# A change to a kernel

A Trainium2 kernel in raw Bass. Each change is traced through the code before it is run; then its result is given, and at the end why.

## The inputs

From the reference program:

~~~python
kernel_name = 'mk_seq_preln_d2_jaxref_r8_a732f0'
~~~

The reference program's inputs, by name, type and shape:

~~~text
L0_attn_resid_pre: float32 [2, 512, 256]
L0_attn_W_Q: float32 [16, 256, 128]
L0_attn_W_K: float32 [16, 256, 128]
L0_attn_W_V: float32 [16, 256, 128]
L0_attn_W_O: float32 [16, 128, 256]
L0_attn_b_Q: float32 [16, 128]
L0_attn_b_K: float32 [16, 128]
L0_attn_b_V: float32 [16, 128]
L0_attn_b_O: float32 [256]
L0_ffn_gate_weight: float32 [16, 256]
L0_ffn_expert_bias: float32 [16]
L0_ffn_gate_proj: float32 [16, 128, 256]
L0_ffn_up_proj: float32 [16, 128, 256]
L0_ffn_down_proj: float32 [16, 256, 128]
L0_ffn_shared_gate: float32 [128, 256]
L0_ffn_shared_up: float32 [128, 256]
L0_ffn_shared_down: float32 [256, 128]
L1_attn_q_w: float32 [256, 256]
L1_attn_k_w: float32 [256, 256]
L1_attn_v_w: float32 [256, 256]
L1_attn_q_b: float32 [256]
L1_attn_k_b: float32 [256]
L1_attn_v_b: float32 [256]
L1_attn_out_w: float32 [256, 256]
L1_attn_out_b: float32 [256]
L1_ffn_gate_w: float32 [16, 256]
L1_ffn_expert_bias: float32 [16]
L1_ffn_w_gate: float32 [16, 128, 256]
L1_ffn_w_up: float32 [16, 128, 256]
L1_ffn_w_down: float32 [16, 256, 128]
L1_ffn_sw_gate: float32 [128, 256]
L1_ffn_sw_up: float32 [128, 256]
L1_ffn_sw_down: float32 [256, 128]
~~~

## The kernel

This version passes the check below. Parts that the changes do not touch are left out, as marked.

~~~python
import itertools
from contextlib import ExitStack
import numpy as np
import concourse.bass as bass
from concourse import mybir
ALU = mybir.AluOpType
ACT = mybir.ActivationFunctionType
AX = mybir.AxisListType
F32 = mybir.dt.float32
F32R = mybir.dt.float32r
BF16 = mybir.dt.bfloat16
P = 128
B, S, D = 2, 512, 256
T = B * S
NT = T // P
QT = S // P
DC = D // P
# ... lines 18 to 22 left out
E, I = 16, 128
# ... lines 24 to 29 left out
H1, DH1 = 16, 16
# ... lines 31 to 43 left out
def build_program(nc, a, out):
    es = ExitStack()
    with es:
        sems = {}
        def sem(name):
            if name not in sems:
                sems[name] = es.enter_context(nc.semaphore(name))
            return sems[name]
        cursor = [(nc.sbuf_base + 31) // 32 * 32]
        def sb(name, shape, dt=F32):
            t = nc.alloc_sbuf_tensor_at(name, shape, dt, offset=cursor[0])
            size = int(np.prod(shape[1:])) * (2 if dt == BF16 else 4)
            cursor[0] += (size + 31) // 32 * 32
            return t
# ... lines 58 to 62 left out
        xT_lo = sb("xT_lo", [P, DC, T], F32R)
# ... lines 64 to 74 left out
        region = cursor[0]
# ... lines 76 to 79 left out
        wqk = [sb(f"wqk_{p}", [P, 2, DC, DH0], F32R) for p in ("hi", "lo")]
        wv_raw = sb("wv_raw", [P, DC, DH0])
        wv = [sb(f"wv_{p}", [P, 2, DC, 2, DH0], F32R) for p in ("hi", "lo")]
        wo_raw = sb("wo_raw", [P, D])
        wo = [sb(f"wo_{p}", [P, D], F32R) for p in ("hi", "lo")]
# ... lines 85 to 99 left out
        z0 = [sb(f"z0_{p}", [P, S], F32R) for p in ("hi", "lo")]
        l0_end = cursor[0]
        def ffn_large(r, f):
            r.ew = [sb(f"ew{f}_{p}", [P, EW_SLOTS, 3 * D], F32R) for p in ("hi", "lo")]
# ... lines 104 to 107 left out
            r.hid = [sb(f"hid{f}_{p}", [P, 2, S], F32R) for p in ("hi", "lo")]
        def ffn_small(r):
            r.gw = [sb(f"gw_{p}", [P, DC, E], F32R) for p in ("hi", "lo")]
# ... lines 111 to 129 left out
            r.wrec = sb("wrec", [P, QT])
            r.cw = sb("cw", [P, 2, QT, E])
            r.cwT = sb("cwT", [E, S])
            r.sexp = sb("sexp", [E, S])
# ... lines 134 to 147 stand in the diff
        ffn_large(ff[1], 1)
        assert cursor[0] <= early1_end
        cursor[0] = early1_end
        qs = sb("qs", [P, 6, S], F32R)
        ks = sb("ks", [P, 6, S], F32R)
        nm1 = sb("nm1", [P, 2, 4 * QT])
        nm_s = sb("nm_s", [P, 2, 8 * QT], F32R)
# ... lines 155 to 161 stand in the diff
        bv_rows = sb("bv_rows", [P, H0 * DH0])
# ... lines 163 to 168 stand in the diff
        zst = sb("zst", [P, 2, S])
        znT = sb("znT", [P, QT, 2, 4 * DH1])
        zc = sb("zc", [P, B * DC, S])
        e1 = sb("e1", [P, 2 * QT, S])
        assert cursor[0] <= late_end
        ps = es.enter_context(nc.psum_tensor("ps", [P, 8, BANK], F32))
        cw_dram = [nc.dram_tensor(f"cw_dram{k}", (E, T), F32).ap() for k in range(2)]
# ... lines 176 to 178 left out
        def wait(eng, name, value):
            if not known(value) or value > 0:
                eng.wait_ge(sem(name), value)
        def valid(n, count):
            return not known(n) or 0 <= n < count
        def ln_stats(dve, k, h):
# ... lines 185 to 195 left out
            dve.tensor_scalar(vareps[:, tiles.start:tiles.stop], meanvar[:, tiles.start:tiles.stop, 1], LN_EPS, None,
                              ALU.add).then_inc(sem("ln_var"), 1)
        def ln_xn(dve, k, h):
            dve.wait_ge(sem("ln_rstd"), 2 * k + h + 1)
            for t in range(h * QT, (h + 1) * QT):
                dve.tensor_scalar(xn[:, t, :], x[:, t, :], meanvar[:, t, 0:1], rstd[:, t:t + 1],
                                  ALU.subtract, ALU.mult).then_inc(sem("xn"), 1)
# ... lines 203 to 207 left out
        def ln_low(dve, k, h):
            for c in range(DC):
                g = DC * h + c
                dve.wait_ge(sem("xT_hi"), 2 * DC * k + g + 1)
                dve.tensor_tensor(xT_lo[:, c, h * S:(h + 1) * S], ps[:, ln_bank(k, h, c), :],
                                  fp(xT_hi[:, c, h * S:(h + 1) * S]), ALU.subtract).then_inc(sem("xT_lo"), 1)
# ... lines 214 to 221 left out
        def ln_pe(pe, k, halves=(0, 1)):
            if k == 0:
                pe.wait_ge(sem("ident"), 16)
            for h in halves:
                for c in range(DC):
                    pe.wait_ge(sem("xn"), k * NT + QT * (h + 1))
                    if (k, h) in RING_T:
                        bank_wait(pe, "xT", DC * (2 * k + h) + c)
# ... lines 230 to 240 left out
        SPOT = {3: (4, 0), 2: (3, 0), 0: (3, 3 * P), 1: (2, 0)}
        TSPOT = {0: (7, 0), 1: (3, P), 3: (3, 0), 2: (4, 2 * P)}
# ... lines 243 to 249 left out
        def a0_pe(pe, i):
# ... lines 251 to 261 left out
            if valid(i + 1, N0):
                n = i + 1
                wait(pe, "q_rot", 2 * n + 2)
                for qi in QORDER:
# ... lines 266 to 268 left out
                    bank, col = SPOT[qi]
# ... lines 270 to 285 left out
            if valid(i, N0):
# ... lines 287 to 289 left out
                for g, js in enumerate(TGROUP):
                    if g:
                        wait(pe, "sgn", of_tile(min(n + 2, N0) if known(n) else n + 2, (0, 3)[g - 1]))
                    for j in js:
                        bank, col = TSPOT[j]
# ... lines 295 to 324 left out
        def a0_act(act, i):
            if valid(i + 2, N0):
                n = i + 2
                for t in range(2):
                    wait(act, "q_ps", of_pair(n + 1, t))
                    wait(act, "q_sin", of_pair(n, t))
                    act.activation(q_in[:, t, :], ps[:, 5 + t, :], ACT.Identity,
                                   bias=bqkv0[:, t, bass.ds(n, 1)]).then_inc(sem("q_ev"), 1)
# ... lines 333 to 337 left out
            if valid(i + 1, N0):
                n = i + 1
                for qi in QORDER:
# ... lines 341 to 344 left out
                    bank, col = SPOT[qi]
# ... lines 346 to 349 left out
            if valid(i, N0):
                n = i
                wait(act, "pv", n)
                for g, js in enumerate(TGROUP):
                    wait(act, "wT_ps", of_group(n + 1, g))
                    for j in js:
                        bank, col = TSPOT[j]
# ... lines 357 to 366 left out
            if valid(i + 1, N0):
                n = i + 1
                for qi in QORDER:
                    wait(act, "nmax", of_tile(n + 1, qi))
                    wait(act, "w", of_tile(n, qi))
                    act.activation(ex[:, qi, ROW[qi]], sabs[:, qi, ROW[qi]], ACT.Exp,
                                   bias=nmax[:, qi:qi + 1]).then_inc(sem("ex"), 1)
# ... lines 374 to 386 left out
        def v_rows(dve, i):
            if valid(pair_head(i), N0):
                n = pair_head(i)
                col = (n % H0 if known(n) else n - batch[0] * H0) * DH0
# ... lines 391 to 394 left out
                dve.tensor_tensor(v0[:, slot_of(2 - odd()), 2 * odd():2 * odd() + 2, :],
                                  ps[:, 2, :].rearrange("p (t d) -> p t d", t=2),
                                  bv_rows[:, bass.ds(col, 2 * DH0)].unsqueeze(1).broadcast_to([P, 2, 2 * DH0]),
                                  ALU.add).then_inc(sem("v0"), 1)
        def a0_dve(dve, i):
            if valid(i + 2, N0):
                n = i + 2
                for t in range(2):
                    wait(dve, "q_ev", of_pair(n + 1, t))
                    dve.scalar_tensor_tensor(out=ps[:, 5 + t, :], in0=ps[:, 5 + t, :], scalar=bqkv0[:, t, bass.ds(n, 1)],
                                             in1=cos0[:, :], op0=ALU.add, op1=ALU.mult).then_inc(sem("q_cos"), 1)
                for t in range(2):
# ... lines 407 to 409 left out
                    dve.tensor_tensor(q_rot[:, par(2), t, :], ps[:, 5 + t, :], q_sin[:, t, :], ALU.add).then_inc(sem("q_rot"), 1)
# ... lines 411 to 425 left out
            if valid(i + 1, N0):
                n = i + 1
                wait(dve, "den", 4 * n + 4)
                dve.tensor_scalar(dene[:, :], den[:, :], 1e-6, None, ALU.add).then_inc(sem("dene"), 1)
# ... lines 430 to 435 left out
            if valid(i + 1, N0):
# ... lines 437 to 439 left out
                for qi in QORDER:
                    dve.scalar_tensor_tensor(out=w[:, qi, ROW[qi]], in0=ex[:, qi, ROW[qi]], scalar=rden[:, qi:qi + 1],
                                             in1=sgn[:, par(1), qi, ROW[qi]], op0=ALU.mult, op1=ALU.mult).then_inc(sem("w"), 1)
# ... lines 443 to 450 left out
        def a0_pool(pool, i):
# ... lines 452 to 455 left out
            if valid(i + 2, N0):
                n = i + 2
                for t in range(2):
                    wait(pool, f"swap{t}", 32 * (n + 1))
                    wait(pool, "q_rot", of_pair(n, t))
                    pool.tensor_tensor(q_sin[:, t, :], q_sw[:, t, :], sin0[:, :], ALU.mult).then_inc(sem("q_sin"), 1)
# ... lines 462 to 486 left out
        def a0_sp(sp, i):
# ... lines 488 to 493 left out
            if valid(i + 2, N0):
                n = i + 2
                for t in range(2):
                    wait(sp, "q_ev", of_pair(n + 1, t))
                    for o in range(2):
                        sp.dma_start(q_sw[o:P:2, t, :], q_in[1 - o:P:2, t, :]).then_inc(sem(f"swap{t}"), 16)
# ... lines 500 to 526 left out
        def a0_steps(eng, step, at=None, i=-4):
# ... lines 528 to 552 left out
        def a0_at_pool(pool, i):
            if i == -3:
                pool.wait_ge(sem("tab0"), 80)
            if H0 - 5 <= i < H0 - 1:
# ... lines 557 to 559 left out
                pool.tensor_tensor(x[:, t:t + 2, :], x[:, t:t + 2, :],
                                   bo_row[:, 0, :].unsqueeze(1).broadcast_to([P, 2, D]), ALU.add).then_inc(sem("x_bo0"), 1)
# ... lines 562 to 621 left out
                pe.wait_ge(sem("xT_lo"), 2 * DC)
# ... lines 623 to 782 left out
        def logits(pe, f, h):
            pe.wait_ge(sem("xT_lo"), DC * (2 * (2 * f + 1) + h + 1))
            if h == 0:
                wait_f(pe, f, "gw_lo", 1)
            if (f, h) == (1, 0):
                bank_wait(pe, "logits", 0)
# ... lines 789 to 793 left out
        def score_turn(pe, f, h):
            wait_f(pe, f, "score_e", h + 1)
            if (f, h) == (1, 0):
                bank_wait(pe, "scoreT", 0)
# ... lines 798 to 800 left out
        def cw_turn(pe, f, h):
# ... lines 802 to 804 left out
            if (f, h) == (1, 0):
                bank_wait(pe, "cwT", 0)
# ... lines 807 to 817 left out
        def cw_weighted(dve, i):
# ... lines 819 to 823 left out
            dve.tensor_tensor(ff[0].guw[:, i % 2, :], ff[0].gu[:, i % 2, :], ps[:, SPREAD_BANK[r], :], ALU.mult).then_inc(sem("guw"), 1)
        def gate(pe, f, i):
            m, h = ITEMS[i]
            pe.wait_ge(sem("xT_lo"), DC * (2 * (2 * f + 1) + h + 1))
# ... lines 828 to 846 left out
        def down(pe, f, i):
            m, h = ITEMS[i]
            wait_f(pe, f, "hid_lo", i + 1)
            if m == 0:
                wait_f(pe, f, "score_rd", h + 1)
                wait_f(pe, f, "cwT", h + 1 if (f, h) != (0, 0) else 0)
                if (f, h) == (1, 0):
                    pe.wait_ge(sem("znT"), QUADS - 1)
# ... lines 855 to 910 left out
        def silu_done(eng, f, n):
            if n > TANH_ITEMS[f]:
                wait_f(eng, f, "silu", n - TANH_ITEMS[f])
            elif n > 0:
                eng.wait_ge(sem("gate_half"), TANH_ITEMS[0] * f + n)
        def silu_by_tanh(dve, f, i):
            half = ff[f].gu[:, i % 2, :]
            dve.wait_ge(sem("tanh"), TANH_ITEMS[0] * f + i + 1)
            dve.scalar_tensor_tensor(out=half, in0=half, scalar=1.0, in1=ps[:, gu_pair(f, i)[0], :],
                                     op0=ALU.add, op1=ALU.mult).then_inc(sem("gate_half"), 1)
# ... lines 921 to 929 left out
        def ew_high(eng, f, i):
            wait_f(eng, f, f"ew_ld{i % RAW_SLOTS}", 16 * (i // RAW_SLOTS + 1))
            wait_f(eng, f, "y", i + 1 - EW_SLOTS)
# ... lines 933 to 972 left out
        def weighted(pool, f, i):
# ... lines 974 to 979 left out
            pool.tensor_tensor(ff[f].guw[:, i % 2, :], ff[f].gu[:, i % 2, :], ff[f].cwb[:, r % CWB_SLOTS, :],
                               ALU.mult).then_inc(sem("guw"), 1)
# ... lines 982 to 997 left out
        def gated(dve, f, i):
# ... lines 999 to 1002 left out
            dst = ff[f].gu
            if ITEMS[i][0] == 0:
                wait_f(dve, f, "hid_lo", i - 1)
                dst = ff[f].guw
            if i < TANH_ITEMS[f]:
                dve.scalar_tensor_tensor(out=dst[:, i % 2, :], in0=ff[f].gu[:, i % 2, :], scalar=0.5, in1=ps[:, gu_pair(f, i)[1], :],
                                         op0=ALU.mult, op1=ALU.mult).then_inc(sem("gu"), 1)
            else:
                dve.tensor_tensor(dst[:, i % 2, :], ff[f].gu[:, i % 2, :], ps[:, gu_pair(f, i)[1], :], ALU.mult).then_inc(sem("gu"), 1)
# ... lines 1012 to 1015 left out
        def y_to_x(dve, f, h):
            wait_f(dve, f, "y", M * (h + 1))
            for k in range(2):
                t = QT * h + 2 * k
                dve.tensor_tensor(x[:, t:t + 2, :], x[:, t:t + 2, :],
                                  ps[:, Y_BANK[f, h][k], :].rearrange("p (t d) -> p t d", t=2), ALU.add).then_inc(sem("x_add"), 1)
# ... lines 1022 to 1056 left out
        def ffn_route(dve, f):
# ... lines 1058 to 1078 left out
            for h in range(2):
# ... lines 1080 to 1082 left out
                dve.tensor_scalar(r.onep[:, :, :], ps[:, SCORET_BANK[f, h], 0:QT * E].rearrange("p (t e) -> p t e", t=QT),
                                  1.0, None, ALU.add).then_inc(sem("score_rd"), 1)
# ... lines 1085 to 1139 left out
                dve.scalar_tensor_tensor(out=r.cw[:, h, :, :], in0=r.chosen[:, :, :], scalar=ROUTE_SCALE[f],
                                         in1=r.wrec[:, :].unsqueeze(2).broadcast_to([P, QT, E]),
                                         op0=ALU.mult, op1=ALU.mult).then_inc(sem("cw"), 1)
                yield
        GROUPS1 = [(t, mt, h) for h in range(2) for mt in range(DC) for t in range(2)]
        QUADS = N1 // 2
        HEADS = 4
        TILES = QUADS * HEADS * QT
        STEPS = QUADS * QT
        SLOTS = 6
        LEAD = 7
        WARM_MAX = range(26, 32)
        LOW_DVE = 4
        S_BANKS = 3
        S_BANK = (3, 0, 1)
        PV_BANK = 2
# ... lines 1156 to 1172 stand in the diff
        STEP_LN, STEP_T0, STEP_LOGIT = 21, 24, 25
        STEP_SPLIT = {21: 0, 22: 1, 23: 2, 27: 3, 28: 4}
        STEP_ITEM = {26: 0, 27: 1, 29: 2, 30: 3, 31: 4}
        STEP_CWT = 28
        TAIL_ZT, TAIL_ZC, TAIL_Y = 5, 6, 7
        def tile_at(n):
            quad, r = divmod(n, HEADS * QT)
# ... lines 1180 to 1194 left out
        def bank_order():
            order = []
            def step(k, j):
                if has_tile(k):
                    order.append(("max", HEADS * (k + LEAD) + j))
                if taken_at(k, j) is not None:
                    order.append(("taken", taken_at(k, j)))
                if zT_at(k, j) is not None:
                    order.append(("zT", zT_at(k, j)))
# ... lines 1204 to 1210 stand in the diff
                for j in range(2):
                    if i in ROW_LEAD:
# ... lines 1213 to 1219 stand in the diff
                    if i in ROW_LEAD:
                        step(ROW_LEAD[i], j)
            rows = len(order)
            for k in range(STEPS):
                for j in range(HEADS):
                    step(k, j)
                order.extend(("y", t) for t in STEP_Y.get(k, ()))
# ... lines 1227 to 1236 left out
            for place, entry in enumerate(order):
                if entry in LATE_BANK:
                    banks[entry] = LATE_BANK[entry]
                    continue
                if place == rows:
                    n = 0
                banks[entry] = (ROW_RING if place < rows else STEP_RING)[n % 4]
# ... lines 1244 to 1250 stand in the diff
            same = [entry for entry in ORDER[:place] if BANK_OF[entry] == BANK_OF[kind, n]]
            if same:
# ... lines 1253 to 1261 stand in the diff
            for part in range(2):
                if part == 0:
                    sp.wait_ge(sem("qk1_hi"), g + 1)
                elif g < LOW_DVE:
                    sp.wait_ge(sem("qk1_lo_dve"), g + 1)
                else:
                    sp.wait_ge(sem("qk1_lo_pool"), g - LOW_DVE + 1)
# ... lines 1269 to 1274 stand in the diff
        def maxima(sp, quad):
            sp.wait_ge(sem("nmT"), quad + 1)
            for pair in range(2):
                for part in range(2):
                    sp.dma_start(fp(qs[ROWS_S + part:P:STK, (2 * quad + pair) % SLOTS, :]),
                                 fp(nmT[part * 16 + pair * 8:part * 16 + pair * 8 + 8, quad % 2, :])
                                 ).then_inc(sem(f"nm_st{quad % 2}"), 16)
        def a1_row_sp(sp, i):
            if i in ONES_AT:
                ones_sp(sp, *ONES_AT[i])
            if i in W1_LOAD_AT:
                part = W1_LOAD_AT[i]
                sp.wait_ge(sem("x_add"), 4)
                sp.dma_start(w1_raw[:, part, :, :], a["w1"][:, part]).then_inc(sem(f"w1_ld{part // 2}"), 16)
            if i == TAB1_AT:
                for dst, name in ((cos1, "cos1"), (sin1, "sin1")):
                    sp.dma_start(dst[:, :], a[name]).then_inc(sem("tab1"), 16)
                sp.dma_start(b1[:, :, :], a["b1"]).then_inc(sem("tab1"), 16)
# ... lines 1293 to 1298 stand in the diff
                for n in range(*ROW_LOADS[i]):
                    load(sp, n)
            if i == NI - 1:
                maxima(sp, 0)
        def loads_after(sp, quad):
            sp.wait_ge(sem("st_ps"), HEADS * QT * (quad + 1))
            for n in range(2 * quad + SLOTS, 2 * quad + SLOTS + 2):
                load(sp, n)
        def a1_sp(sp):
# ... lines 1308 to 1322 stand in the diff
            maxima(sp, 5)
# ... lines 1324 to 1351 stand in the diff
            slot, rows = head_rows(quad, j, ROWS_S)
            if n % 8 == 0:
                pe.wait_ge(sem(f"stage_ld{slot}"), 32 * ((2 * quad + j // 2) // SLOTS + 1))
            bank_wait(pe, "max", n)
            if n in WARM_MAX:
                warm(pe, 2, BANK_OF["max", n], xT_hi[:, 0, :])
            pe.matmul(ps[:, BANK_OF["max", n], :], qs[rows, slot, qi * P:(qi + 1) * P], ks[rows, slot, :],
                      start=True, stop=True).then_inc(sem("s1"), 1)
        def taken_pe(pe, quad):
            pe.wait_ge(sem("nm_lo"), quad + 1)
            bank_wait(pe, "taken", quad)
            pe.transpose(ps[0:2 * HEADS * QT, BANK_OF["taken", quad], 0:P], fp(nm_s[:, quad % 2, :]), ident[:, :]
                         ).then_inc(sem("nmT_ps"), 1)
        def zT_pe(pe, quad):
            pe.wait_ge(sem("zst"), quad + 1)
            if quad < QUADS - 1:
                bank_wait(pe, "zT", quad)
            bank = BANK_OF["zT", quad] if quad < QUADS - 1 else ZT_TAIL
            for i in range(QT):
                last = pe.transpose(ps[:, bank, i * P:(i + 1) * P], zst[:, quad % 2, i * P:(i + 1) * P], ident[:, :])
            last.then_inc(sem("zT"), 1)
        def zc_pe(pe, ch):
            pe.wait_ge(sem("znT"), 2 * ch + 2)
            if ch < B * DC - 1:
                bank_wait(pe, "zc", ch)
            bank = BANK_OF["zc", ch] if ch < B * DC - 1 else ZC_TAIL
# ... lines 1378 to 1380 left out
        def slot_pe(pe, k, j):
            if has_tile(k):
                maximum_pe(pe, HEADS * (k + LEAD) + j)
            if taken_at(k, j) is not None:
                taken_pe(pe, taken_at(k, j))
            if zT_at(k, j) is not None:
                zT_pe(pe, zT_at(k, j))
# ... lines 1388 to 1400 stand in the diff
                for j in (0, 1) if part == 0 else (2, 3):
# ... lines 1402 to 1408 stand in the diff
            quad, kt = divmod(s, QT)
            if s == 0 and j == 0:
                pe.wait_ge(sem("max"), HEADS * LEAD)
            if kt == 0 and j == 0:
                pe.wait_ge(sem("vx_one"), quad // QT + 1)
                wait(pe, "zst", quad)
                pe.wait_ge(sem("v1"), quad // QT * 2 + 2)
            pe.wait_ge(sem("e1"), HEADS * s + j + 1)
            pe.matmul(ps[2 * DH1 * j:2 * DH1 * (j + 1), PV_BANK, :], vx[quad // QT][:, kt, HEADS * (quad % QT) + j, :],
                      e1[:, s % 2 * HEADS + j, :], start=kt == 0, stop=kt == QT - 1, skip_group_check=True).then_inc(sem("pv1"), 1)
# ... lines 1419 to 1421 left out
        def a1_tail_pe(pe, i):
            if i == TAIL_ZT:
                pe.wait_ge(sem("e1"), HEADS * STEPS)
# ... lines 1425 to 1427 left out
            if i == TAIL_Y:
                pe.wait_ge(sem("zc"), B * DC)
                for t in range(QT):
                    y_pe(pe, QT + t, t // 2, t % 2 * D)
        def a1_pe(pe):
            def scores(n):
# ... lines 1434 to 1438 left out
                if n == 0:
                    pe.wait_ge(sem("max"), HEADS * (LEAD - 1) + 1)
# ... lines 1441 to 1447 left out
            for s in range(STEPS):
# ... lines 1449 to 1461 left out
                        gate(pe, 1, item)
                    if item is not None and j == 2:
                        up(pe, 1, item)
# ... lines 1465 to 1471 stand in the diff
                    ln_pe(pe, 2, (1,))
                if s == STEP_T0:
                    ln_pe(pe, 3, (0,))
                if s == STEP_CWT:
# ... lines 1476 to 1481 stand in the diff
            if g == 4:
                act.wait_ge(sem("stk_st"), 16 * 3 * 4)
            act.activation(qk1[0][:, t, mt, :], rr[:, g % 2, :], ACT.Copy).then_inc(sem("qk1_hi"), 1)
        def take(act, quad):
            act.wait_ge(sem("nmT_ps"), quad + 1)
            wait(act, f"nm_st{quad % 2}", 64 * (quad // 2))
            act.activation(nmT[:, quad % 2, :], ps[0:2 * HEADS * QT, BANK_OF["taken", quad], 0:P], ACT.Copy).then_inc(sem("nmT"), 1)
        def chunk(act, ch):
            act.wait_ge(sem("zcT"), ch + 1)
            act.activation(zc[:, ch, :], ps[:, BANK_OF["zc", ch] if ch < B * DC - 1 else ZC_TAIL, :], ACT.Copy).then_inc(sem("zc"), 1)
        def read_out(act, quad):
            act.wait_ge(sem("pv1"), HEADS * QT * (quad + 1))
            wait(act, "zT", quad - 1)
            act.activation(zst[:, quad % 2, :], ps[:, PV_BANK, :], ACT.Copy).then_inc(sem("zst"), 1)
        def w1_high(act, part):
            act.wait_ge(sem(f"w1_ld{part // 2}"), 32)
            act.activation(w1[0][:, part, :, :], w1_raw[:, part, :, :], ACT.Copy).then_inc(sem("w1_hi"), 1)
        def w1_low(dve, part):
            dve.wait_ge(sem("w1_hi"), part + 1)
            dve.tensor_tensor(w1[1][:, part, :, :], w1_raw[:, part, :, :], fp(w1[0][:, part, :, :]),
                              ALU.subtract).then_inc(sem("w1_lo"), 1)
        def a1_row_act(act, i):
            if i in W1_AT:
                w1_high(act, W1_AT[i])
            if i == ROW_T:
# ... lines 1507 to 1512 stand in the diff
            if i == TAIL_ZC:
                chunk(act, B * DC - 1)
        def a1_act(act):
            for s in range(STEPS):
                for j in range(HEADS):
                    n = HEADS * s + j
                    act.wait_ge(sem("st_ps"), n + 1)
                    wait(act, "pv1", HEADS * (s - 2) + j + 1)
                    act.activation(e1[:, s % 2 * HEADS + j, :], ps[:, S_BANK[n % S_BANKS], :], ACT.Exp, scale=SCALE1).then_inc(sem("e1"), 1)
                    if j == 1 and s % QT == 0 and s > 0:
                        read_out(act, s // QT - 1)
                if taken_at(s, TAKEN_AT) is not None:
# ... lines 1525 to 1530 stand in the diff
                    ln_act(act, 2, (1,))
                if s == STEP_T0:
                    ln_act(act, 3, (0,))
# ... lines 1534 to 1547 left out
                if s in STEP_SPLIT:
                    if STEP_SPLIT[s] == 0:
                        act.wait_ge(sem("v1"), 4)
                    ew_high_act(act, 1, STEP_SPLIT[s])
        def low(eng, g):
            t, mt, h = GROUPS1[g]
# ... lines 1554 to 1567 stand in the diff
                               bo_row[:, 1, :].unsqueeze(1).broadcast_to([P, QT, D]), ALU.add).then_inc(sem("x_bo"), 1)
        def a1_row_pool(pool, i):
            if i == ROW_ONE:
# ... lines 1571 to 1578 stand in the diff
            ln_pool(pool, 2, (1,))
# ... lines 1580 to 1587 stand in the diff
            ln_xn(pool, 3, 0)
            gw_low(pool, 1)
            for i in range(3):
                ew_low(pool, 1, i)
            for i in range(3, 5):
                ew_low(pool, 1, i)
            for i in range(1, 5):
# ... lines 1595 to 1610 stand in the diff
                              ps[:, BANK_OF["v", v], :].rearrange("p (t h d) -> p t h d", t=2, h=H1),
                              bv1[:, :].rearrange("p (h d) -> p h d", h=H1).unsqueeze(1).broadcast_to([P, 2, H1, DH1]),
                              ALU.add).then_inc(sem("v1"), 1)
        def maximum_dve(dve, n):
            quad, j, qi = tile_at(n)
            col = j * QT + qi
            dve.wait_ge(sem("s1"), n + 1)
            dve.tensor_reduce(nm1[:, quad % 2, col:col + 1], ps[:, BANK_OF["max", n], :], AX.X, ALU.max,
# ... lines 1619 to 1626 left out
        def normal(dve, quad):
            zt = ps[:, BANK_OF["zT", quad] if quad < QUADS - 1 else ZT_TAIL, :].rearrange("p (i j d) -> p i j d", i=QT, j=HEADS)
            dve.wait_ge(sem("zT"), quad + 1)
            dve.reciprocal(rd[:, :, :], zt[:, :, :, DH1]).then_inc(sem("rd"), 1)
            dve.wait_ge(sem("rd"), quad + 1)
            wait(dve, "zcT", quad // 2)
            dve.tensor_tensor(znT[:, :, quad % 2, :].rearrange("p i (j d) -> p i j d", j=HEADS), zt[:, :, :, 0:DH1],
                              rd[:, :, :].unsqueeze(3).broadcast_to([P, QT, HEADS, DH1]), ALU.mult).then_inc(sem("znT"), 1)
        def slot_dve(dve, k, j):
            if has_tile(k):
                maximum_dve(dve, HEADS * (k + LEAD) + j)
# ... lines 1638 to 1652 stand in the diff
                    low(dve, ROW_HIGH[i])
                if i in W1_AT:
                    w1_low(dve, W1_AT[i])
            if i in ROW_LEAD:
                for j in (0, 1) if part == 0 else (2, 3):
                    slot_dve(dve, ROW_LEAD[i], j)
        def a1_tail_dve(dve, i):
# ... lines 1660 to 1663 left out
            if i == TAIL_Y:
                for k in range(2):
# ... lines 1666 to 1668 left out
                    dve.tensor_tensor(x[:, t:t + 2, :], x[:, t:t + 2, :],
                                      ps[:, k, :].rearrange("p (t d) -> p t d", t=2), ALU.add).then_inc(sem("x_add"), 1)
        def a1_dve(dve):
            def y_add(t, bank):
                dve.wait_ge(sem("y1"), t + 1)
                dve.tensor_tensor(x[:, t, :], x[:, t, :], ps[:, bank, 0:D], ALU.add).then_inc(sem("y_add"), 1)
                if t % 2 == 1:
                    dve.wait_ge(sem("y_add"), t + 1)
# ... lines 1677 to 1709 left out
        def _(sp):
# ... lines 1711 to 1719 left out
            for dst, name in ((cos0, "cos0"), (sin0, "sin0")):
                sp.dma_start(dst[:, :], a[name]).then_inc(sem("tab0"), 16)
# ... lines 1722 to 1733 left out
        def _(pe):
# ... lines 1735 to 1741 left out
            pe.wait_ge(sem("xT_lo"), DC)
# ... lines 1743 to 1770 left out
def _rope_tables():
    pos = np.arange(S, dtype=np.float32)
    inv0 = (1.0 / np.float32(10000.0) ** (np.arange(0, DH0, 2, dtype=np.float32) / np.float32(DH0))).astype(np.float32)
    f0 = (pos[None, :] * inv0[:, None]).astype(np.float32)
    cos0, sin0 = np.repeat(np.cos(f0), 2, 0), np.repeat(np.sin(f0), 2, 0)
# ... lines 1776 to 1783 stand in the diff
        return m.reshape(-1, P, m.shape[-1]).transpose(1, 0, 2)
    i = {k: np.asarray(v) for k, v in i.items()}
    d = {"x": i["L0_attn_resid_pre"].reshape(T, D), "ident": np.eye(P, dtype=np.float32)}
    d["cos0"], d["sin0"], d["cos1"], d["sin1"] = _rope_tables()
    def heads(wt):
        return wt.reshape(H0, DC, P, DH0).transpose(0, 2, 1, 3)
    d["wqk0"] = np.stack([heads(i["L0_attn_W_Q"]), heads(i["L0_attn_W_K"])], axis=2)
    d["wv0"] = heads(i["L0_attn_W_V"])
    d["wo0"] = i["L0_attn_W_O"].reshape(H0, DH0, D)
    bias = np.stack([i["L0_attn_b_Q"], i["L0_attn_b_K"], i["L0_attn_b_V"]])
    d["bqkv0"] = np.tile(bias.transpose(2, 0, 1), (1, 1, B))
    d["bo0"] = i["L0_attn_b_O"].reshape(DC, P).T
    lower = np.arange(GROUPS)[None, :] < np.arange(GROUPS)[:, None]
    d["lower4"] = lower.astype(np.float32).reshape(-1)
    names = (("gate_weight", "expert_bias", "gate_proj", "up_proj", "down_proj", "shared_gate", "shared_up", "shared_down"),
             ("gate_w", "expert_bias", "w_gate", "w_up", "w_down", "sw_gate", "sw_up", "sw_down"))
    for f in range(2):
        gate_w, ebias, g, u, dn, sg, su, sd = (i[f"L{f}_ffn_{n}"] for n in names[f])
        d[f"gw{f}"] = chunks(gate_w.T)
        d[f"ebias{f}"] = ebias
# ... lines 1804 to 1814 stand in the diff
def kernel(**inputs):
    import concourse.bacc as bacc
    from concourse.bass_utils import run_bass_kernel_spmd
# ... lines 1818 to 1820 left out
    out = nc.dram_tensor("out", (T, D), F32, kind="ExternalOutput").ap()
# ... lines 1822 to 1824 left out
~~~

## The check

Each version is built for the chip and then run in the instruction-level simulator with its race detector on. The run must end, and the outputs must be finite and agree with the reference within bounds. A version can fail by a data race, a semaphore race, a deadlock, NaN or inf, wrong values, a read of memory that it has not written, or a refusal by the build. The simulator fills memory that was never written with NaN and refuses most reads of bytes that still belong to an earlier tile. The race detector takes semaphore waits and drains, with what follows from them, as order. Queue order serves between TensorE's matmuls and transposes, except in the row-tile case below; on another engine it does not order a compute instruction's write after an earlier compute instruction's read, whatever the distance. It also counts as data races, when nothing orders them, two engines on one PSUM bank and 32-partition quadrant, reads included; two matmuls from different row tiles of one tiling mode into one bank and quadrant; and two Pool instructions in which different Q7 cores both read or both write the same 16 partitions, the cores being counted from each operand's start partition. A wait on an engine's compute instruction covers its earlier compute instructions. Most reads of SBUF or PSUM bytes last written under another tensor's name are refused, padding included.

## Change 1, to the kernel above

~~~diff
--- before.py
+++ after.py
@@ -134,14 +134,14 @@
         ff = [Tiles(), Tiles()]
         small = Tiles()
         cursor[0] = region
-        w1_raw = sb("w1_raw", [P, 6, DC, D])
+        w1_raw = sb("w1_raw", [P, 4, DC, D])
         early1 = cursor[0]
-        w1 = [sb(f"w1_{p}", [P, 5, DC, D], F32R) for p in ("hi", "lo")]
+        w1 = [sb(f"w1_{p}", [P, 3, DC, D], F32R) for p in ("hi", "lo")]
         cos1 = sb("cos1", [P, S])
         sin1 = sb("sin1", [P, S])
-        b1 = sb("b1", [P, 4, DC])
+        b1 = sb("b1", [P, 2, DC])
         bv1 = sb("bv1", [P, D])
-        rc, rs, rr = (sb(f"{name}", [P, 2, S]) for name in ("rc", "rs", "rr"))
+        qe, qw, rc, rs, rr = (sb(f"{name}", [P, 2, S]) for name in ("qe", "qw", "rc", "rs", "rr"))
         qk1 = [sb(f"qk1_{p}", [P, 2, DC, S], F32R) for p in ("hi", "lo")]
         early1_end = cursor[0]
         cursor[0] = early1
@@ -155,7 +155,7 @@
         nmT = sb("nmT", [8 * QT, 2, P], F32R)
         rd = sb("rd", [P, QT, 4])
         vx = [sb("vx_0", [P, QT, H1, 2 * DH1])]
-        late = cursor[0]
+        late = cursor[0] = max(cursor[0], l0_end)
         ffn_large(ff[0], 0)
         late_end = cursor[0]
         cursor[0] = ff[0].hid_at
@@ -163,6 +163,7 @@
         assert cursor[0] <= late_end and late >= l0_end
         cursor[0] = late_end
         ffn_small(small)
+        print("MEM", region, l0_end, late, late_end, cursor[0], nc.sbuf_usable_end)
         assert cursor[0] <= nc.sbuf_usable_end
         cursor[0] = late
         vx.append(sb("vx_1", [P, QT, H1, 2 * DH1]))
@@ -1156,17 +1157,16 @@
         TAKEN_AT, ZT_AT, ZC_AT = 1, 1, 2
         ZT_TAIL, ZC_TAIL = 2, 3
         ROW_STATS, ROW_T = 19, 20
-        ROW_GROUP = {21: ((0, 0), (0, 1)), 22: ((1, 0), (1, 1)), 23: ((2, 0), (2, 1)), 24: ((3, 0),), 25: ((3, 1),)}
+        ROW_GROUP = {21: 0, 22: 1, 23: 2, 24: 3}
         ROW_V = {25: 0, 26: 1}
-        ROW_HIGH = {22: 0, 23: 1, 24: 2, 26: 3}
+        ROW_HIGH = {22: 0, 23: 1, 24: 2, 25: 3}
         ROW_LEAD = {27: -7, 28: -6, 29: -5, 30: -4, 31: -3, 32: -2, NI: -1}
-        ROW_STACK = {23: 0, 24: 1, 26: 2, 27: 3}
+        ROW_STACK = {23: 0, 24: 1, 25: 2, 26: 3}
         ROW_LOADS = {25: (0, 4), 29: (4, SLOTS)}
         ROW_BO, ROW_ONE = 27, 8
         STEP_T1 = 3
-        STEP_GROUP = {(4, 1): (4, 0), (4, 3): (4, 1), (5, 1): (5, 0), (5, 3): (5, 1), (7, 2): (6, 0), (8, 2): (6, 1),
-                      (9, 3): (7, 0), (10, 3): (7, 1)}
-        STEP_HIGH = {5: 4, 6: 5, 9: 6, 11: 7}
+        STEP_GROUP = {(4, 1): 4, (5, 1): 5, (7, 2): 6, (8, 2): 7}
+        STEP_HIGH = {6: 4, 7: 5, 9: 6, 10: 7}
         STEP_V = {(12, 2): 2, (13, 2): 3}
         STEP_BO = 6
         STEP_Y = {19: (0, 1), 20: (2, 3)}
@@ -1204,7 +1204,7 @@
                 if zc_at(k, j) is not None:
                     order.append(("zc", zc_at(k, j)))
                 if (k, j) in STEP_GROUP:
-                    order.append(("qk", 2 * STEP_GROUP[k, j][0] + STEP_GROUP[k, j][1]))
+                    order.append(("qk", STEP_GROUP[k, j]))
                 if (k, j) in STEP_V:
                     order.append(("v", STEP_V[k, j]))
             for i in range(ROW_T, NI + 1):
@@ -1213,7 +1213,8 @@
                         step(ROW_LEAD[i], j)
                 if i == ROW_T:
                     order.extend(("xT", 2 * DC * 2 + c) for c in range(DC))
-                order.extend(("qk", 2 * g + sw) for g, sw in ROW_GROUP.get(i, ()))
+                if i in ROW_GROUP:
+                    order.append(("qk", ROW_GROUP[i]))
                 if i in ROW_V:
                     order.append(("v", ROW_V[i]))
                 for j in range(2, HEADS):
@@ -1244,7 +1245,7 @@
                 n += 1
             return order, banks
         ORDER, BANK_OF = bank_order()
-        DONE_BY = {"max": "max", "taken": "nmT", "zT": "znT", "zc": "zc", "qk": "rs", "v": "v1", "y": "y_add", "xT": "xT_lo",
+        DONE_BY = {"max": "max", "taken": "nmT", "zT": "znT", "zc": "zc", "qk": "qk1_cos", "v": "v1", "y": "y_add", "xT": "xT_lo",
                    "logits": "score_e", "scoreT": "score_rd", "cwT": "cwT"}
         def bank_wait(eng, kind, n):
             place = ORDER.index((kind, n))
@@ -1253,9 +1254,9 @@
                 kind, n = same[-1]
                 eng.wait_ge(sem(DONE_BY[kind]), n + 1 + (2 if kind in ("logits", "scoreT", "cwT") else 0))
         ONES_AT = {4: (0, 0), 5: (0, 1), 6: (1, 0), 7: (1, 1)}
-        W1_LOAD_AT = {7 + part: part for part in range(6)}
+        W1_LOAD_AT = {7 + part: part for part in range(4)}
         TAB1_AT = 14
-        W1_AT = {11 + 2 * part: part for part in range(5)}
+        W1_AT = {11 + 2 * part: part for part in range(3)}
         def stack(sp, g):
             t, mt, h = GROUPS1[g]
             rows = stk_dram[t].rearrange("(b h r) s -> b h r s", b=B, r=STK)[h, mt * H1 // 2:(mt + 1) * H1 // 2]
@@ -1269,6 +1270,11 @@
                 for j in range(3):
                     if PARTS[j][t] == part:
                         sp.dma_start(rows[:, j * DH1:(j + 1) * DH1, :], fp(qk1[part][:, t, mt, :])).then_inc(sem("stk_st"), 16)
+        def swap_halves(sp, g):
+            sp.wait_ge(sem("qk1_ev"), g + 1)
+            wait(sp, "rs", g - 1)
+            for o in range(2):
+                sp.dma_start(qw[o:P:2, g % 2, :], qe[1 - o:P:2, g % 2, :]).then_inc(sem(f"qk1_sw{g % 2}"), 16)
         def load(sp, n):
             for t, dst in enumerate((qs, ks)):
                 sp.dma_start(fp(dst[:, n % SLOTS, :]), stk_dram[t][n * P:(n + 1) * P, :]).then_inc(sem(f"stage_ld{n % SLOTS}"), 16)
@@ -1293,6 +1299,8 @@
                 sp.dma_start(bv1[:, :], a["bv1"].partition_broadcast(P)).then_inc(sem("tab1"), 16)
             if i in ROW_STACK:
                 stack(sp, ROW_STACK[i])
+            if i in ROW_GROUP:
+                swap_halves(sp, ROW_GROUP[i])
             if i in ROW_LOADS:
                 sp.wait_ge(sem("stk_st"), 16 * 3 * (2 if ROW_LOADS[i][0] == 0 else 4))
                 sp.wait_ge(sem("ones_st"), 16 * 8)
@@ -1308,15 +1316,19 @@
             ffn_sp(sp, 1)
             maxima(sp, 1)
             loads_after(sp, 0)
+            swap_halves(sp, 4)
+            swap_halves(sp, 5)
             maxima(sp, 2)
             stack(sp, 4)
             stack(sp, 5)
             sp.wait_ge(sem("stk_st"), 16 * 3 * 6)
+            swap_halves(sp, 6)
             loads_after(sp, 1)
+            swap_halves(sp, 7)
             maxima(sp, 3)
             stack(sp, 6)
+            stack(sp, 7)
             loads_after(sp, 2)
-            stack(sp, 7)
             maxima(sp, 4)
             sp.wait_ge(sem("stk_st"), 16 * 3 * 8)
             loads_after(sp, 3)
@@ -1324,28 +1336,27 @@
             loads_after(sp, 4)
             maxima(sp, 6)
             maxima(sp, 7)
-        def group_pe(pe, g, sw):
+        def group_pe(pe, g):
             t, mt, h = GROUPS1[g]
-            bank_wait(pe, "qk", 2 * g + sw)
-            if sw == 0:
-                pe.wait_ge(sem("xT_lo"), 2 * DC * 2 + DC * (h + 1))
-                pe.wait_ge(sem("w1_lo"), 2 * t + 2)
+            bank_wait(pe, "qk", g)
+            pe.wait_ge(sem("xT_lo"), 2 * DC * 2 + DC * (h + 1))
+            pe.wait_ge(sem("w1_lo"), t + 1)
             if g == 0:
                 wait_f(pe, 0, "gu", PAIR_UNTIL)
             for j in range(3 * DC):
                 ch, (pw, px) = j // 3, PARTS[j % 3]
-                last = pe.matmul(ps[:, BANK_OF["qk", 2 * g + sw], :], w1[pw][:, 2 * t + sw, ch, mt * P:(mt + 1) * P],
+                last = pe.matmul(ps[:, BANK_OF["qk", g], :], w1[pw][:, t, ch, mt * P:(mt + 1) * P],
                                  half_of((xT_hi, xT_lo)[px][:, ch, :], h), start=j == 0, stop=j == 3 * DC - 1)
             last.then_inc(sem("qk1_ps"), 1)
         def v_pe(pe, v):
             bank_wait(pe, "v", v)
-            pe.wait_ge(sem("w1_lo"), 5)
+            pe.wait_ge(sem("w1_lo"), 3)
             for t2 in range(2):
                 t = 2 * v + t2
                 for j in range(3 * DC):
                     ch, (pw, px) = j // 3, PARTS[j % 3]
                     last = pe.matmul(ps[:, BANK_OF["v", v], t2 * D:(t2 + 1) * D], (xT_hi, xT_lo)[px][:, ch, t * P:(t + 1) * P],
-                                     w1[pw][:, 4, ch, :], start=j == 0, stop=j == 3 * DC - 1)
+                                     w1[pw][:, 2, ch, :], start=j == 0, stop=j == 3 * DC - 1)
             last.then_inc(sem("v1_ps"), 1)
         def maximum_pe(pe, n):
             quad, j, qi = tile_at(n)
@@ -1388,13 +1399,13 @@
             if zc_at(k, j) is not None:
                 zc_pe(pe, zc_at(k, j))
             if (k, j) in STEP_GROUP:
-                group_pe(pe, *STEP_GROUP[k, j])
+                group_pe(pe, STEP_GROUP[k, j])
             if (k, j) in STEP_V:
                 v_pe(pe, STEP_V[k, j])
         def a1_row_pe(pe, i, part):
             if part == 1:
-                for g, sw in ROW_GROUP.get(i, ()):
-                    group_pe(pe, g, sw)
+                if i in ROW_GROUP:
+                    group_pe(pe, ROW_GROUP[i])
                 if i in ROW_V:
                     v_pe(pe, ROW_V[i])
             if i in ROW_LEAD:
@@ -1402,7 +1413,7 @@
                     slot_pe(pe, ROW_LEAD[i], j)
         def y_pe(pe, t, bank, col):
             for ch in range(DC):
-                last = pe.matmul(ps[:, bank, col:col + D], zc[:, t // QT * DC + ch, t % QT * P:(t % QT + 1) * P], w1_raw[:, 5, ch, :],
+                last = pe.matmul(ps[:, bank, col:col + D], zc[:, t // QT * DC + ch, t % QT * P:(t % QT + 1) * P], w1_raw[:, 3, ch, :],
                                  start=ch == 0 and col == 0, stop=ch == DC - 1, skip_group_check=True)
             last.then_inc(sem("y1"), 1)
         def pv_pe(pe, s, j):
@@ -1465,7 +1476,7 @@
                 for n, t in enumerate(STEP_Y.get(s, ())):
                     if t == 0:
                         pe.wait_ge(sem("zc"), DC)
-                        pe.wait_ge(sem("w1_ld2"), 32)
+                        pe.wait_ge(sem("w1_ld1"), 32)
                     bank_wait(pe, "y", t)
                     y_pe(pe, t, BANK_OF["y", t], 0)
                 if s == STEP_T1:
@@ -1476,6 +1487,14 @@
                     cw_turn(pe, 1, 0)
                 if item in (3, 4):
                     down(pe, 1, item - 3)
+        def evict(act, g):
+            t, mt, h = GROUPS1[g]
+            act.wait_ge(sem("qk1_ps"), g + 1)
+            if g == 0:
+                act.wait_ge(sem("tab1"), 16 * 4)
+            wait(act, f"qk1_sw{g % 2}", 32 * (g // 2))
+            act.activation(qe[:, g % 2, :], ps[:, BANK_OF["qk", g], :], ACT.Identity,
+                           bias=b1[:, t, mt:mt + 1]).then_inc(sem("qk1_ev"), 1)
         def high(act, g):
             t, mt, h = GROUPS1[g]
             act.wait_ge(sem("rr"), g + 1)
@@ -1507,6 +1526,8 @@
                 ln_act(act, 2, (0,))
             if i in ROW_HIGH:
                 high(act, ROW_HIGH[i])
+            if i in ROW_GROUP:
+                evict(act, ROW_GROUP[i])
             if i in ROW_LEAD and taken_at(ROW_LEAD[i], TAKEN_AT) is not None:
                 take(act, taken_at(ROW_LEAD[i], TAKEN_AT))
         def a1_tail_act(act, i):
@@ -1525,6 +1546,9 @@
                     take(act, taken_at(s, TAKEN_AT))
                 if zc_at(s, ZC_AT) is not None:
                     chunk(act, zc_at(s, ZC_AT))
+                for j in range(HEADS):
+                    if (s, j) in STEP_GROUP:
+                        evict(act, STEP_GROUP[s, j])
                 if s in STEP_HIGH:
                     high(act, STEP_HIGH[s])
                 if s == STEP_T1:
@@ -1554,14 +1578,19 @@
             eng.wait_ge(sem("qk1_hi"), g + 1)
             eng.tensor_tensor(qk1[1][:, t, mt, :], rr[:, g % 2, :], fp(qk1[0][:, t, mt, :]),
                               ALU.subtract).then_inc(sem("qk1_lo_dve" if g < LOW_DVE else "qk1_lo_pool"), 1)
-        def rotated(pool, g):
-            pool.wait_ge(sem("rs"), 2 * (g + 1))
-            wait(pool, "qk1_hi", g - 1)
+        def turned(pool, g):
+            pool.wait_ge(sem(f"qk1_sw{g % 2}"), 32 * (g // 2 + 1))
+            wait(pool, "rr", g - 1)
+            pool.tensor_tensor(rs[:, g % 2, :], qw[:, g % 2, :], sin1[:, :], ALU.mult).then_inc(sem("rs"), 1)
+        def rotated(eng, g):
+            eng.wait_ge(sem("rs"), g + 1)
+            eng.wait_ge(sem("qk1_cos"), g + 1)
+            wait(eng, "qk1_hi", g - 1)
             if g - 2 < LOW_DVE:
-                wait(pool, "qk1_lo_dve", g - 1)
+                wait(eng, "qk1_lo_dve", g - 1)
             else:
-                wait(pool, "qk1_lo_pool", g - 1 - LOW_DVE)
-            pool.tensor_tensor(rr[:, g % 2, :], rc[:, g % 2, :], rs[:, g % 2, :], ALU.add).then_inc(sem("rr"), 1)
+                wait(eng, "qk1_lo_pool", g - 1 - LOW_DVE)
+            eng.tensor_tensor(rr[:, g % 2, :], rc[:, g % 2, :], rs[:, g % 2, :], ALU.add).then_inc(sem("rr"), 1)
         def x_bias(pool, h):
             pool.wait_ge(sem("xn"), 2 * NT + QT * (h + 1))
             pool.tensor_tensor(x[:, h * QT:(h + 1) * QT, :], x[:, h * QT:(h + 1) * QT, :],
@@ -1571,8 +1600,8 @@
                 for h in range(B):
                     if h == 0:
                         pool.memset(vx[h][:, :, :, DH1:2 * DH1], 1.0).then_inc(sem("vx_one"), 1)
-            if i in ROW_GROUP and ROW_GROUP[i][-1][1] == 1:
-                rotated(pool, ROW_GROUP[i][-1][0])
+            if i in ROW_GROUP:
+                turned(pool, ROW_GROUP[i])
             if i == ROW_BO:
                 x_bias(pool, 0)
         def a1_pool(pool):
@@ -1580,8 +1609,11 @@
             ln_xn(pool, 2, 1)
             pool.memset(vx[1][:, :, :, DH1:2 * DH1], 1.0).then_inc(sem("vx_one"), 1)
             for g in range(4, 8):
+                turned(pool, g)
                 rotated(pool, g)
-                low(pool, g)
+                if g % 2 == 1:
+                    low(pool, g - 1)
+                    low(pool, g)
                 if g == 5:
                     x_bias(pool, 1)
             ln_pool(pool, 3, (0,))
@@ -1595,16 +1627,13 @@
                 weighted(pool, 1, i)
                 if i in (2, 4):
                     ew_low(pool, 1, 4 + i // 2)
-        def group_dve(dve, g, sw):
+        def group_dve(dve, g):
             t, mt, h = GROUPS1[g]
-            dst, table = ((rc, cos1), (rs, sin1))[sw]
-            dve.wait_ge(sem("qk1_ps"), 2 * g + sw + 1)
+            dve.wait_ge(sem("qk1_ev"), g + 1)
             wait(dve, "rr", g - 1)
-            if (g, sw) == (0, 0):
-                dve.wait_ge(sem("tab1"), 16 * 4)
-            dve.scalar_tensor_tensor(out=dst[:, g % 2, :], in0=ps[:, BANK_OF["qk", 2 * g + sw], :],
-                                     scalar=b1[:, 2 * t + sw, mt:mt + 1], in1=table[:, :],
-                                     op0=ALU.add, op1=ALU.mult).then_inc(sem("rs"), 1)
+            dve.scalar_tensor_tensor(out=rc[:, g % 2, :], in0=ps[:, BANK_OF["qk", g], :],
+                                     scalar=b1[:, t, mt:mt + 1], in1=cos1[:, :],
+                                     op0=ALU.add, op1=ALU.mult).then_inc(sem("qk1_cos"), 1)
         def v_dve(dve, v):
             dve.wait_ge(sem("v1_ps"), v + 1)
             dve.tensor_tensor(vx[v // 2][:, v % 2 * 2:v % 2 * 2 + 2, :, 0:DH1],
@@ -1638,15 +1667,17 @@
             if zT_at(k, j) is not None:
                 normal(dve, zT_at(k, j))
             if (k, j) in STEP_GROUP:
-                group_dve(dve, *STEP_GROUP[k, j])
+                group_dve(dve, STEP_GROUP[k, j])
             if (k, j) in STEP_V:
                 v_dve(dve, STEP_V[k, j])
         def a1_row_dve(dve, i, part):
             if part == 0 and i == ROW_T:
                 ln_xn(dve, 2, 0)
             if part == 1:
-                for g, sw in ROW_GROUP.get(i, ()):
-                    group_dve(dve, g, sw)
+                if i in ROW_HIGH:
+                    rotated(dve, ROW_HIGH[i])
+                if i in ROW_GROUP:
+                    group_dve(dve, ROW_GROUP[i])
                 if i in ROW_V:
                     v_dve(dve, ROW_V[i])
                 if i in ROW_HIGH:
@@ -1776,8 +1807,8 @@
     sin0[0::2] *= -1.0
     inv1 = (1.0 / np.float32(10000.0) ** (np.arange(0, DH1, 2, dtype=np.float32) / np.float32(DH1))).astype(np.float32)
     f1 = (pos[None, :] * inv1[:, None]).astype(np.float32)
-    cos1 = np.tile(np.concatenate([np.cos(f1), np.cos(f1)]), (P // DH1, 1))
-    sin1 = np.tile(np.concatenate([-np.sin(f1), np.sin(f1)]), (P // DH1, 1))
+    cos1, sin1 = (np.tile(np.repeat(v, 2, 0), (P // DH1, 1)) for v in (np.cos(f1), np.sin(f1)))
+    sin1[0::2] *= -1.0
     return cos0, sin0, cos1, sin1
 def _layout(i):
     def chunks(m):
@@ -1804,11 +1835,12 @@
         every = [(sg, su, sd)] + [(g[e], u[e], dn[e]) for e in range(E)]
         d[f"ew{f}"] = np.stack([np.concatenate([chunks(g_.T).reshape(P, D), chunks(u_.T).reshape(P, D), dn_.T], axis=1)
                                 for g_, u_, dn_ in every])
-    swap = (np.arange(D) // DH1) * DH1 + (np.arange(D) + DH1 // 2) % DH1
+    place = np.arange(D)
+    pairs = place // DH1 * DH1 + place % 2 * (DH1 // 2) + place % DH1 // 2
     q, k = i["L1_attn_q_w"], i["L1_attn_k_w"]
-    d["w1"] = np.stack([chunks(m.T) for m in (q, q[swap], k, k[swap], i["L1_attn_v_w"], i["L1_attn_out_w"])], axis=1)
+    d["w1"] = np.stack([chunks(m.T) for m in (q[pairs], k[pairs], i["L1_attn_v_w"], i["L1_attn_out_w"])], axis=1)
     qb, kb = i["L1_attn_q_b"], i["L1_attn_k_b"]
-    d["b1"] = np.stack([v.reshape(DC, P).T for v in (qb, qb[swap], kb, kb[swap])], axis=1)
+    d["b1"] = np.stack([v.reshape(DC, P).T for v in (qb[pairs], kb[pairs])], axis=1)
     d["bv1"] = i["L1_attn_v_b"]
     d["bo1"] = i["L1_attn_out_b"].reshape(DC, P).T
     return {k: np.ascontiguousarray(v) for k, v in d.items()}
~~~

### Trace

1. Hunks in order.
 - SBUF: `w1_raw` 6→4 parts, `w1` 5→3, `b1` 4→2; new `qe`, `qw` `[P,2,S]`; `late` becomes at least `l0_end`; a print.
 - Schedules: one bank per group in `ROW_GROUP`/`STEP_GROUP`. `ROW_HIGH` moves g3 to 25, `ROW_STACK` moves g2 to 25 and g3 to 26. `STEP_HIGH` moves too.
 - Bank order: `qk` entries indexed by g, released by `qk1_cos`.
 - SP: `W1_LOAD_AT`, `W1_AT`; new `swap_halves` (`qk1_sw0/1`); row and step placement; `stack(7)` moved up.
 - PE: `group_pe`, `v_pe`, `y_pe` part indices, waits `w1_lo` and `w1_ld1`.
 - ACT: new `evict` (`qk1_ev`). Pool: `turned` (`rs`), `rotated` shared with DVE (`rr`). DVE: `group_dve` writes only `rc`.
 - Host: `pairs` permutation, interleaved tables.

2. Space. `w1_raw` loses 2·2·256·4 = 4096 bytes. From `early1`: old 20480+4096+32+1024+12288+16384 = 54304; new 12288+4096+32+1024+20480+16384 = 54304. The overlay of `ff[1]` has the same room. `late` can only fall or be held at `l0_end`, which the old `late` already met by its assert. The total does not grow.

3. Does the 4096-byte shift put new tensors on live bytes? `early1` tensors are first written in FFN0 rows, after `sp.wait_ge(sem("x_add"), 4)` for the DMAs. `vx_0` can reach into `z0`; its memset is at row 8, in the middle of FFN0. The Pool's preceding waits there are left out, so this closes only as far as the printed lines go. For `ff[1]` over `qe`/`qw`: ACT's first split waits `v1` 4. `qe` is read by the swap DMAs, whose `qk1_sw` the Pool waits in `turned`; `qw` is read by `turned`, and `rotated` waits its `rs`. The last `high(7)` waits `rr` 8, so `sin1` is finished too before ACT reaches step 21.

4. Host arithmetic. `pairs` sends place 2m to m and 2m+1 to m+8 inside each 16-wide head, for q and k alike, so the dot product is unchanged. Tables repeat each frequency twice, with the sine negative at even places: place 2m gets q[m]cos − q[m+8]sin. `qw[o:P:2]` takes `qe[1-o:P:2]`, the partner. The values agree. Parts: q 0, k 1, v 2, out 3. `w1_lo` waits t+1 and 3 match three lows; `w1_ld1` 32 covers parts 2 and 3.

5. PSUM and the new chain. `evict` reads the bank after `qk1_ps` g+1; `group_dve` reads it after `qk1_ev` g+1, so ACT and DVE never share it unordered. The bank is reused after `qk1_cos`, which follows both. `evict` takes an fp32 PSUM input and a `[P,1]` fp32 bias into SBUF, and the Pool operands are all SBUF; both are legal. `b1` and the tables: `evict(0)` waits `tab1` 64, all four loads; DVE and Pool inherit it through `qk1_ev` and `qk1_sw`.

6. Slot reuse with g%2. `qe`: `evict(2)` waits `qk1_sw0` 32. `qw`: `swap_halves(2)` waits `rs` 1. `rs`: `turned(2)` waits `rr` 1. `rc`: `group_dve(2)` waits `rr` 1. `rr`: `rotated(2)` waits `qk1_hi` 1 and `qk1_lo_dve` 1. On `qk1_sw0`, group 2's DMAs follow `qk1_ev` 3, and `evict(2)` needed all 32 of group 0, so no count is shared. `rr` passes from DVE to Pool: `rotated(4)` waits `qk1_cos` 5, incremented by DVE after `low(3)`, which needed `qk1_hi` 4 and thereby `rr` 4. Ordered.

7. Deadlock in rows. Row 22: DVE runs `rotated(0)` (needs `turned(0)`, from swap 0 in row 21), giving `rr` 1; ACT then does `high(0)` and `evict(1)`; DVE continues with `group_dve(1)` and `low(0)`. Rows 23 to 25 repeat it with g+1. In the steps, swap 6 stands behind `stack(5)`, which needs `high(5)` at step 7 and `low(5)`; neither needs swap 6, because `evict(6)` waits only `qk1_ps` 7 and `qk1_sw0` 96. No cycle is seen.

8. DRAM staging, `stk_st`. Each `stack` issues three DMAs with `.then_inc(sem("stk_st"), 16)`, 48 per group. The row function on SP reads, in order: `stack(sp, ROW_STACK[i])`, `swap_halves(...)`, then for `ROW_LOADS`: `sp.wait_ge(sem("stk_st"), 16 * 3 * (2 if ROW_LOADS[i][0] == 0 else 4))`. `ROW_LOADS` still has 25: (0, 4), so row 25 waits 96.
 Before the change, stacks 0 and 1 were at rows 23 and 24 and stack 2 at row 26. At the wait exactly 96 had been issued, so 96 meant both groups had landed.
 Now stack 2 is at row 25, ahead of the wait. Issued by then: 3·48 = 144. Is 96 still proof of groups 0 and 1?

9. What could order stacks 0 and 1 before stack 2? `stack(2)` waits `qk1_hi` 3 and `qk1_lo_dve` 3 only. Those come from `high(2)`, `low(2)` and `rotated(2)`, none of which waits `stk_st`; the first such wait in the compute chain is `high`'s `if g == 4`. The swap DMAs between wait `qk1_ev` and `rs`, neither tied to `stk_st`. Same queue is no help: the Trainium skill's DMA page says completion is not FIFO per issuing engine, and that two DMAs in flight sharing one semaphore can fill each other's count. Group 2's 48 can therefore stand in for group 1's unfinished 48, with stack 0's 48 making 96.

10. Consequence. The loads n = 0..3 read `stk_dram` rows of the first head groups, written by g0 = (0,0,0) and g1 = (1,0,0). g2 = (0,1,0) writes the other half of the heads. If the wait passes on g2's increments, those loads are unordered with g1's writes, so a data race on DRAM also stands behind it. The `stk_st` wait comes before the loads and is itself the ambiguous one.

11. Other `stk_st` waits. Row 29 waits 192 with stacks 0 to 3 issued, exactly 192. In `a1_sp`, 288 stands after stack 5, exact; 384 after stack 7, exact. `loads_after(2)` now follows stacks 6 and 7 but has no `stk_st` wait of its own; it needs groups 4 and 5, already covered by 288. ACT's 192 in `high(4)` comes before `stack(4)` can issue. Only row 25 is wrong.

12. Weighing. Arithmetic, space, banks and slot rotation close. The certain flaw is at row 25: a threshold of 96 on a semaphore with 144 increments already issued from DMAs that nothing orders. It is a property of the program on every schedule, and it is met at the wait, before the DRAM reads that it leaves unordered. The forecast is a semaphore race, with a DRAM data race as the second possibility.

Verdict before the run: it fails with a semaphore race (chance of passing: 10 in 100).

### Result

The version failed with a semaphore race.

~~~text
SemaphoreRace: SP (I-829) waits for semaphore $135 stk_st >= 96, which can be met by SP (I-798) (incremented it to 16), SP (I-799) (incremented it to 32), SP (I-801) (incremented it to 48), SP (I-811) (incremented it to 64), SP (I-812) (incremented it to 80), SP (I-814) (incremented it to 96) and also by SP (I-811) (incremented it to 64), SP (I-812) (incremented it to 80), SP (I-814) (incremented it to 96), SP (I-824) (incremented it to 112), SP (I-825) (incremented it to 128), SP (I-827) (incremented it to 144): on hardware the wait may pass after either.
~~~

## Trying a fix

Steps 8 to 10 found this: I-811 to I-814 are group 1's stack, I-824 to I-827 group 2's, and either can lift `stk_st` from 48 to 96. The row 25 wait must count all three stacks issued, 144; this keeps the change's `ROW_STACK`.

~~~diff
--- before.py
+++ after.py
@@ -1303,5 +1303,5 @@
                 swap_halves(sp, ROW_GROUP[i])
             if i in ROW_LOADS:
-                sp.wait_ge(sem("stk_st"), 16 * 3 * (2 if ROW_LOADS[i][0] == 0 else 4))
+                sp.wait_ge(sem("stk_st"), 16 * 3 * (3 if ROW_LOADS[i][0] == 0 else 4))
                 sp.wait_ge(sem("ones_st"), 16 * 8)
                 for n in range(*ROW_LOADS[i]):
~~~

At row 25 exactly 144 increments have been issued, and group 3's stack follows the wait on SP, so 144 means that groups 0 to 2 have landed. Those DMAs wait on nothing behind this wait, so no deadlock arises. The later counts 192, 288 and 384 are exact. The remaining risk is a fault the race hid: `vx_0` moved 4096 bytes down, or a slot or step order resting on left-out lines. The printed chains close, so a pass is likelier. Chance of passing: 77 in 100.

The patched version passed the check.

The pass confirms the 144 wait, in the simulator only, as the patched version was not run on a chip. The patch cures the fault with more order than needed: the loads of n 0 to 3 now also wait for group 2, which they do not read. Putting the `ROW_LOADS` block before `stack` would make 96 exact again and leave those loads free of group 2.

## Why change 1 failed

The deciding rule is in the Trainium skill's DMA page: completion is not FIFO per issuing engine, and DMAs in flight on one semaphore can fill each other's count. Among DMAs in flight on one semaphore, an increment that a wait did not count is safe only if it is ordered after the wait or after the increments that were counted. In the passing kernel `26: 2` in `ROW_STACK` kept group 2 behind the wait.

A chip could be harmed: the loads of n 0 to 3 may read `stk_dram` before it is written (not run).

The trace in hindsight. Right, by the right cause: steps 8 and 9 decided it. Step 9 takes group 1 as the one left out; the message's set leaves out group 0, and neither is ordered, so both readings hold.

Step 7 is false in "Rows 23 to 25 repeat it with g+1": `ROW_GROUP` ends at 24, so row 25 has `rotated(3)`, `high(3)` and `low(3)` but no `evict` or `group_dve`. Step 1 files `W1_AT` under SP, but it is read in `a1_row_act` and `a1_row_dve`. The finding is unaffected.

Step 3 rests on left-out lines for `vx_0` over `z0`; the patched version keeps that layout, so the check accepts it. Its pass likewise closes, for the check, the other steps on banks, slots and deadlock. The DRAM race of step 10 is absent there.

To carry over. When a change moves a DMA that increments a shared semaphore ahead of a fixed-threshold wait, recount the increments already issued at that wait: unless the later DMA is ordered after the earlier ones' completion, the threshold must equal the issued total.
